# A change to a kernel

A Trainium2 kernel in raw Bass. Each change is traced through the code before it is run; then its result is given, and at the end why.

## The inputs

The reference program's inputs, by name, type and shape:

~~~text
r_items: int32 [2048]
r_users: int32 [2048]
r_history_users: int32 [2048, 100]
L0_rec_item_table: float32 [12500, 128]
L0_rec_user_table: float32 [62500, 128]
L0_rec_W1: float32 [384, 1024]
L0_rec_b1: float32 [1024]
L0_rec_g1: float32 [1024]
L0_rec_be1: float32 [1024]
L0_rec_a1: float32 [1]
L0_rec_W2: float32 [1024, 512]
L0_rec_b2: float32 [512]
L0_rec_g2: float32 [512]
L0_rec_be2: float32 [512]
L0_rec_a2: float32 [1]
L0_rec_W3: float32 [512, 1]
L0_rec_b3: float32 [1]
~~~

## The kernel

This version passes the check below. Parts that the changes do not touch are left out, as marked.

~~~python
from contextlib import ExitStack
import concourse.bass as bass
from concourse import mybir
P = 128
F32 = mybir.dt.float32
I32 = mybir.dt.int32
ALU = mybir.AluOpType
ACT = mybir.ActivationFunctionType
AX_X = mybir.AxisListType.X
GROUP = 4
GROUPS = 4
RING = GROUP * GROUPS
MIN_SLOTS = 20
TOP = 8
END_PARTS = ((0, 2), (2, 1), (3, 1))
OWN_SLOTS = 5
DICE_EPS = 0.001
BN_EPS = 1e-05
CHUNK = 256
FILLERS = (10, 5)
def recommender_kernel(nc, items, users, history, item_table, user_table, W1, b1, g1, be1, a1,
                       W2, b2, g2, be2, a2, W3, b3, out):
    B, HIST = history.shape
    N_ITEM, D = item_table.shape
    N_USER = user_table.shape[0]
    D_IN, D1 = W1.shape
    D2 = W2.shape[1]
    TILES = B // P
    KX, M1, M2 = D_IN // P, D1 // P, D2 // P
    spans = [(0, P), (P, P)] + [(b, CHUNK) for b in range(CHUNK, B, CHUNK)]
    N_SPANS = len(spans)
    NARROW = 2
    DIRECT = 4
    QUARTER = 4 * P
    Z_DVE = 2
    FIRST = 2 * P
    EARLY = 8
    LOW, HIGH = HIST // 2, HIST - MIN_SLOTS
    BINS = HIGH - LOW + 1
    LAST, LAST_ITEM = N_USER - 1, N_ITEM - 1
    SLOTS = TILES * HIST
    COLS = SLOTS + HIST + 2 * RING
    PAIRS = SLOTS // GROUP + TILES + 1
    assert D == P and D_IN == 3 * P and B % CHUNK == 0 and TILES * P == B
    assert CHUNK == 2 * P and N_USER % 2 == 0 and BINS * TILES <= 512 and 2 * TILES * TILES <= 512
    with ExitStack() as ctx:
        def sb(name, shape, dt=F32):
            return ctx.enter_context(nc.sbuf_tensor(name, shape, dt))
        def sem(name):
            return ctx.enter_context(nc.semaphore(name))
        h1 = sb("h1", [P, M1, B])
        w1 = sb("w1", [P, KX, D1])
        w2 = sb("w2", [P, M1, D2])
        wide = sb("wide", [P, 4 * B])
        work = sb("work", [P, 3 * M1 * CHUNK])
        WHOSE, OUT = HIST, HIST + 2
        ROW = HIST + 4
        people = wide[:, 0:TILES * ROW].rearrange("p (t x) -> p t x", x=ROW)
        at = TILES * ROW
        own_rows = [wide[:, at + i * TILES * D:at + (i + 1) * TILES * D].rearrange("p (s d) -> p s d", d=D) for i in range(2)]
        at += 2 * TILES * D
        slot_no = wide[:, at:at + COLS]
        at += COLS
        own_places = [room.rearrange("p (s b) -> p s b", b=P)
                      for room in (wide[:, at:at + OWN_SLOTS * P], work[:, 3 * M1 * CHUNK - OWN_SLOTS * P:3 * M1 * CHUNK])]
        assert at + OWN_SLOTS * P <= 4 * B
        n_idx = TILES * HIST
        assert 2 * M1 == TILES
        places = h1[:, :, B - 2 * P:B].rearrange("p m (j b) -> p m j b", b=P)
        assert n_idx <= B - 2 * P
        hist_raw = h1[:, 0, 0:n_idx].bitcast(I32)
        hist_fix = h1[:, 1, 0:n_idx]
        is_last = h1[:, 2, 0:n_idx]
        hist_low = h1[:, 3, 0:n_idx]
        bin_ranks = h1[:, 4, 0:BINS * TILES]
        slot_part = h1[:, 5, 0:TILES * TILES]
        reached = h1[:, 6, 0:BINS * TILES]
        stream = work[:, 0:COLS].bitcast(I32)
        raw = work[:, COLS:COLS + GROUP * PAIRS]
        score = work[:, COLS + GROUP * PAIRS:COLS + 2 * GROUP * PAIRS]
        assert COLS + 2 * GROUP * PAIRS <= 3 * M1 * CHUNK
        h2 = wide[:, 0:M2 * B].rearrange("p (m b) -> p m b", m=M2)
        dev = [work[:, i * M1 * CHUNK:(i + 1) * M1 * CHUNK] for i in range(3)]
        gate = h1.rearrange("p m b -> p (m b)")[:, 0:TILES * D2].rearrange("p (t f) -> p t f", f=D2)
        zw = h1.rearrange("p m b -> p (m b)")[:, TILES * D2:2 * TILES * D2].rearrange("p (m b) -> p m b", m=M2)
        assert 2 * TILES * D2 <= M1 * B
        back = w1.rearrange("p k n -> p (k n)")[:, 4 * CHUNK:4 * CHUNK + TILES * P].rearrange("p (t b) -> p t b", b=P)
        assert 4 * CHUNK + TILES * P <= KX * D1
        col_tree = w1.rearrange("p k n -> p (k n)")[:, 0:4 * CHUNK]
        ids_raw = sb("ids_raw", [P, 2 * TILES], I32)
        ids_fix = sb("ids_fix", [P, 2 * TILES])
        ids_far = sb("ids_far", [P, 2 * TILES])
        ids_upto = sb("ids_upto", [P, 2 * TILES])
        goes_on = sb("goes_on", [P, 2 * TILES])
        own_sum = sb("own_sum", [P, 2 * TILES])
        own_idx = sb("own_idx", [P, 2 * TILES], I32)
        next_row = sb("next_row", [P, 2, D])
        next_idx = sb("next_idx", [P, 2], I32)
        lasts_row = sb("lasts_row", [P, TILES])
        rank_row = sb("rank_row", [P, TILES])
        rank_sb = sb("rank_sb", [P, TILES])
        more_places = [sb(f"more_places{i}", [P, P]) for i in range(2)]
        own_rank = sb("own_rank", [P, 2, TILES])
        most_f = sb("most_f", [1, 2])
        more = sb("more", [1, 2], I32)
        half_no = sb("half_no", [P, 1])
        last_no = sb("last_no", [P, 1])
        bin_no = sb("bin_no", [P, BINS])
        col_no = sb("col_no", [P, P])
        tile_floor = sb("tile_floor", [P, TILES])
        not_after = sb("not_after", [P, TILES, TILES])
        not_before = sb("not_before", [P, P])
        bin_rows = sb("bin_rows", [P, BINS])
        bin_ends = sb("bin_ends", [P, BINS])
        bin_base = sb("bin_base", [P, BINS])
        whose = sb("whose", [P, TILES, 2])
        fewest = sb("fewest", [P, TILES])
        fewest_no = sb("fewest_no", [P, TILES])
        left = sb("left", [P, TILES])
        slots = sb("slots", [P, TILES])
        tile_slots = sb("tile_slots", [P, TILES], I32)
        ends_f = sb("ends_f", [P, TILES + 1])
        ends = sb("ends", [P, TILES + 1], I32)
        top = sb("top", [P, TOP])
        slot_idx = sb("slot_idx", [P, RING], I32)
        rows = sb("rows", [P, RING, D])
        dev_sq = rows.rearrange("p j d -> p (j d)")
        assert RING * D >= M1 * CHUNK
        prod = sb("prod", [P, GROUP, D])
        scaled = sb("scaled", [P, GROUP, D])
        ranked = sb("ranked", [P, 2, ROW])
        own = sb("own", [P, 2, D])
        last_row = sb("last_row", [P, D])
        last_item = sb("last_item", [P, D])
        last_prod = sb("last_prod", [P, D])
        last_score = sb("last_score", [P, 1])
        last_weight = sb("last_weight", [P, 1])
        last_scaled = sb("last_scaled", [P, D])
        both_T = sb("both_T", [P, 2 * P])
        pooled_T = sb("pooled_T", [P, P])
        ident = sb("ident", [P, P])
        mean_of1 = sb("mean_of1", [P, P])
        ones = sb("ones", [P, P])
        n_par = 3 * M1 + 4 * M2
        par_rows = sb("par_rows", [n_par, P])
        par = sb("par", [P, n_par])
        alphas = sb("alphas", [P, 2])
        rest = sb("rest", [P, 2])
        over = sb("over", [P, 2])
        bias3 = sb("bias3", [P, 1])
        stats1 = sb("stats1", [P, M1, TILES, 6])
        stats2 = sb("stats2", [P, M2, N_SPANS - 1, 6])
        mv = sb("mv", [P, M1, 2])
        mv_end = sb("mv_end", [P, M1, 2])
        bn_v = sb("bn_v", [P, M1])
        bn_s = sb("bn_s", [P, M1])
        bn_r = sb("bn_r", [P, M1])
        bn_m = sb("bn_m", [P, M1])
        scale1 = sb("scale1", [P, M1])
        shift1 = sb("shift1", [P, M1])
        scale2 = sb("scale2", [P, M2])
        shift2 = sb("shift2", [P, M2])
        col_sum = sb("col_sum", [P, CHUNK])
        sq_sum = sb("sq_sum", [P, CHUNK])
        var_eps = sb("var_eps", [P, 1])
        root = [sb(f"root{i}", [P, CHUNK]) for i in range(2)]
        stats3 = sb("stats3", [P, TILES, 6])
        mv3 = sb("mv3", [P, TILES, 2])
        var2 = sb("var2", [P, TILES])
        root2 = sb("root2", [P, TILES])
        inv2 = sb("inv2", [P, TILES])
        guess = sb("guess", [P, TILES - EARLY])
        minus_arg = sb("minus_arg", [P, TILES])
        y_sum = sb("y_sum", [P, TILES])
        root_dry = sb("root_dry", [P, 1])
        at_place = sb("at_place", [P, TILES, TILES])
        y_placed = sb("y_placed", [P, TILES, TILES])
        y_out = sb("y_out", [P, TILES])
        b1c, g1c, be1c = (par[:, i * M1:(i + 1) * M1] for i in range(3))
        b2c, g2c, be2c, w3c = (par[:, 3 * M1 + i * M2:3 * M1 + (i + 1) * M2] for i in range(4))
        ps = ctx.enter_context(nc.psum_tensor("ps", [P, 8, 512], F32))
        most_ps = ps[0:1, 0, 0:2 * P].rearrange("p (i b) -> p i b", b=P)
        bins_ps = ps[:, 2, 0:BINS]
        before_ps = ps[:, 2, 64:64 + BINS]
        ids_neg = ps[:, 1, 0:2 * TILES]
        ids_slot = ps[:, 1, 32:32 + 2 * TILES]
        ids_in = ps[:, 1, 64:64 + 2 * TILES]
        lasts = ps[:, 1, 96:96 + TILES]
        lasts_cut = ps[:, 1, 112:112 + TILES]
        rank = ps[:, 0, 2 * P:2 * P + TILES]
        rank_bins = ps[:, 1, 144:144 + TILES]
        same = ps[:, 1, 256:512].rearrange("p (t u) -> p t u", u=TILES)
        own_slots = [ps[:, 3, i * TILES * TILES:(i + 1) * TILES * TILES].rearrange("p (s t) -> p s t", t=TILES) for i in range(2)]
        hist_sign = [ps[:, 4 + 2 * i:6 + 2 * i, :].rearrange("p a f -> p (a f)")[:, 0:n_idx // 2] for i in range(2)]
        in_bin = ps[:, 4, 0:BINS * TILES].rearrange("p (c t) -> p c t", t=TILES)
        rows_ps = ps[:, 6, 0:ROW]
        own_ps = ps[:, 7, 0:2 * D]
        filler_ps = ps[:, 7, 3 * P:4 * P]
        par_ps = ps[:, 2, 256:256 + n_par]
        pooled_ps = ps[:, 1, 0:P]
        l1_ps = ps[:, 2:4, :].rearrange("p a (m b) -> p (a m) b", b=P)
        user_now = ps[:, 4, 0:D]
        turn_ps = ps[:, 5, 0:2 * P]
        l2_ps = [ps[:, 2 * i:2 * i + 2, :].rearrange("p a (m b) -> p (a m) b", b=CHUNK) for i in range(2)]
        idle_ps = ps[:, 0, 0:P]
        avg_ps = [ps[:, 4 + 3 * i, 0:CHUNK] for i in range(2)]
        inv_ps = [ps[:, 5, i * CHUNK:(i + 1) * CHUNK] for i in range(2)]
        var_ps = ps[:, 6, 0:CHUNK]
        counted_ps = [ps[:, i, :] for i in range(3)]
        turned_ps = [ps[:, 3 + i, :] for i in range(2)]
        y_ps = ps[:, 0, 0:TILES]
        weighted_ps = [ps[:, 5 + i, :] for i in range(3)]
        ids_loaded = sem("ids_loaded")
        hist_loaded = [sem(f"hist_loaded{i}") for i in range(2)]
        par_loaded = sem("par_loaded")
        alphas_loaded = sem("alphas_loaded")
        last_loaded = sem("last_loaded")
        w1_loaded = sem("w1_loaded")
        w2_loaded = sem("w2_loaded")
        consts_made = sem("consts_made")
        prep = sem("prep")
        slots_counted = sem("slots_counted")
        most_turned = sem("most_turned")
        most_ready = sem("most_ready")
        own_found = sem("own_found")
        next_found = [sem(f"next_found{i}") for i in range(2)]
        own_moved = [sem(f"own_moved{i}") for i in range(2)]
        own_landed = [sem(f"own_landed{i}") for i in range(2)]
        own_ranked = sem("own_ranked")
        dried = sem("dried")
        signs_made = sem("signs_made")
        hist_fixed = sem("hist_fixed")
        keys_low = sem("keys_low")
        keys_fixed = sem("keys_fixed")
        flags_set = sem("flags_set")
        bins_counted = sem("bins_counted")
        bins_summed = sem("bins_summed")
        places_found = sem("places_found")
        more_found = [sem(f"more_found{i}") for i in range(2)]
        more_used = [sem(f"more_used{i}") for i in range(2)]
        own_places_found = [sem(f"own_places_found{i}") for i in range(2)]
        whose_kept = sem("whose_kept")
        plan_ready = sem("plan_ready")
        par_turned = sem("par_turned")
        par_ready = sem("par_ready")
        own_placed = [sem(f"own_placed{i}") for i in range(2)]
        rows_placed = sem("rows_placed")
        tile_kept = sem("tile_kept")
        slot_no_made = sem("slot_no_made")
        turned = sem("turned")
        both_kept = sem("both_kept")
        top_found = sem("top_found")
        keys_cut = sem("keys_cut")
        sorted_out = sem("sorted_out")
        idx_ready = sem("idx_ready")
        landed = [sem(f"landed{j}") for j in range(RING)]
        arrived = sem("arrived")
        stream_over = sem("stream_over")
        user_set = sem("user_set")
        item_set = sem("item_set")
        user_kept = sem("user_kept")
        last_dotted = sem("last_dotted")
        last_weighed = sem("last_weighed")
        last_ready = sem("last_ready")
        multiplied = sem("multiplied")
        dotted = sem("dotted")
        scored = sem("scored")
        slot_scaled = sem("slot_scaled")
        rows_free = sem("rows_free")
        end_scaled = sem("end_scaled")
        end_multiplied = sem("end_multiplied")
        end_dotted = sem("end_dotted")
        end_scored = sem("end_scored")
        slot_summed = sem("slot_summed")
        pooled = sem("pooled")
        pooled_kept = sem("pooled_kept")
        l1_done = sem("l1_done")
        l1_kept = sem("l1_kept")
        stats_done = sem("stats_done")
        passed = sem("passed")
        aggregated = [sem(f"aggregated{n}") for n in (1, 2)]
        bn_rooted = [sem(f"bn_rooted{n}") for n in (1, 2)]
        bn_step = [sem(f"bn_step{n}") for n in (1, 2)]
        bn_ready = [sem(f"bn_ready{n}") for n in (1, 2)]
        normed_act = sem("normed_act")
        normed_other = sem("normed_other")
        normed_first = sem("normed_first")
        col_step = sem("col_step")
        col_summed = sem("col_summed")
        avg_ready = sem("avg_ready")
        dev_ready = sem("dev_ready")
        squared = sem("squared")
        sq_step = sem("sq_step")
        sq_summed = sem("sq_summed")
        var_ready = sem("var_ready")
        rooted = sem("rooted")
        inverted = sem("inverted")
        arg_ready = sem("arg_ready")
        gated = sem("gated")
        dice_done = sem("dice_done")
        l2_done = sem("l2_done")
        l2_kept = sem("l2_kept")
        l2_stats_done = sem("l2_stats_done")
        z_normed = sem("z_normed")
        z_first = sem("z_first")
        z_turned = sem("z_turned")
        z_weighted = sem("z_weighted")
        z_for_count = sem("z_for_count")
        z_counted = sem("z_counted")
        zw_pool = sem("zw_pool")
        guessed = sem("guessed")
        var2_ready = sem("var2_ready")
        rooted2 = sem("rooted2")
        inv2_step = sem("inv2_step")
        arg2_ready = sem("arg2_ready")
        gated2 = sem("gated2")
        y_summed = sem("y_summed")
        backs_made = sem("backs_made")
        y_moved = sem("y_moved")
        y_home = sem("y_home")
        y_kept = sem("y_kept")
        stored = sem("stored")
        N_CONSTS = 16
        N_FIRST, N_IDENT = 3, 5
        def hold(eng, semaphore, value):
            if not isinstance(value, int):
                eng.wait_ge(semaphore, value)
                eng.sem_inc(passed, 1)
            elif value > 0:
                eng.wait_ge(semaphore, value)
        def end_of(eng, t):
            return eng.value_load(ends[0:1, t + 1:t + 2], min_val=MIN_SLOTS * (t + 1), max_val=HIST * (t + 1))
        def more_of(eng, i):
            return eng.value_load(more[0:1, i:i + 1], min_val=1, max_val=TILES - OWN_SLOTS)
        def chunk(c):
            return slice(spans[c][0], spans[c][0] + spans[c][1])
        def tiles_of(c):
            return range(spans[c][0] // P, (spans[c][0] + spans[c][1]) // P)
        def dev_of(c):
            return dev[c % 3][:, 0:M1 * spans[c][1]]
        def by_block(flat, m):
            return flat.rearrange("p (m b) -> p m b", m=m)
        def stats_of(c):
            return () if c == 0 else (0, slice(0, CHUNK)) if c == 1 else (c - 1, chunk(c))
        def by_other(c):
            return range(3, M1) if c == 0 else range(0, M1) if c in (2, 4) else range(5, M1) if c == 3 else range(M1 - 2, M1)
        def others(c):
            return sum(len(by_other(x)) for x in range(1, c + 1))
# ... lines 349 to 373 left out
        def _(pool):
# ... lines 375 to 385 left out
            nc.gpsimd.memset(ones[:, :], 1.0).then_inc(consts_made, 1)
            nc.gpsimd.iota(bin_no[:, :], [[1, BINS]], base=LOW, channel_multiplier=0,
                           allow_small_or_imprecise_dtypes=True).then_inc(consts_made, 1)
            nc.gpsimd.memset(not_before[:, :], -1.0).then_inc(consts_made, 1)
# ... lines 390 to 405 left out
            def gather_own(i, of, idx):
                nc.gpsimd.indirect_dma_start(of, None, (user_table, item_table)[i],
                                             bass.IndirectOffsetOnAxis(idx, 0)).then_inc(own_landed[i], 16)
# ... lines 409 to 413 left out
            for i in range(2):
                with pool.Fori(0, more_of(pool, i)) as s:
                    hold(pool, own_moved[i], s + 1)
                    nc.gpsimd.tensor_copy(next_idx[:, i:i + 1], own_idx[:, bass.ds(s + (i * TILES + OWN_SLOTS), 1)]).then_inc(next_found[i], 1)
                    hold(pool, next_found[i], s + 1)
                    gather_own(i, next_row[:, i, :], next_idx[:, i:i + 1])
            def gather(q, j):
                s = q * GROUP + j
                nc.gpsimd.indirect_dma_start(rows[:, s, :], None, user_table,
                                             bass.IndirectOffsetOnAxis(slot_idx[:, s:s + 1], 0)).then_inc(landed[s], 16)
            def relay(q, count):
                for j in range(GROUP):
                    pool.wait_ge(landed[q * GROUP + j], count)
                    pool.sem_inc(arrived, 1)
# ... lines 428 to 435 left out
            assert RING == 16
            with pool.Fori(1, rings) as r:
                for q in range(GROUPS):
                    hold(pool, idx_ready, GROUPS * r + (q + 1))
# ... lines 440 to 450 left out
            def normalise(c):
                for k in by_other(c):
                    nc.gpsimd.tensor_scalar(h1[:, k, chunk(c)], h1[:, k, chunk(c)], scale1[:, k:k + 1],
                                            shift1[:, k:k + 1], ALU.mult, ALU.add).then_inc(normed_other, 1)
# ... lines 455 to 477 left out
        def _(dve):
# ... lines 479 to 497 left out
            def find_own(i, c, n, at):
                square = [P, TILES, TILES]
                nc.vector.tensor_tensor(own_slots[i], ids_slot[:, c].unsqueeze(1).to_broadcast(square),
                                        col_no[:, 0:TILES].unsqueeze(2).to_broadcast(square), ALU.is_equal).then_inc(prep, 1)
                dve.wait_ge(prep, at + 1)
                by_slot = slot_part.rearrange("p (s t) -> p s t", t=TILES)
                nc.vector.tensor_tensor(by_slot, own_slots[i], ids_fix[:, c].unsqueeze(1).to_broadcast(square), ALU.mult).then_inc(prep, 1)
                dve.wait_ge(prep, at + 2)
                nc.vector.tensor_reduce(own_sum[:, c], by_slot, AX_X, ALU.add).then_inc(prep, 1)
                dve.wait_ge(prep, at + 3)
                nc.vector.tensor_copy(own_idx[:, c], own_sum[:, c]).then_inc(own_found, 1)
# ... lines 509 to 529 left out
            dve.wait_ge(prep, 20)
            nc.vector.tensor_tensor(in_bin, lasts_cut.unsqueeze(1).to_broadcast([P, BINS, TILES]),
                                    bin_no[:, :].unsqueeze(2).to_broadcast([P, BINS, TILES]), ALU.is_equal).then_inc(prep, 1)
            dve.wait_ge(prep, 21)
            nc.vector.tensor_reduce(bin_rows[:, :], in_bin, AX_X, ALU.add).then_inc(bins_counted, 1)
# ... lines 535 to 542 left out
            dve.wait_ge(bins_summed, 2)
            nc.vector.tensor_tensor_scan(bin_ends[:, :], ones[:, 0:BINS], bins_ps, 0.0, ALU.mult, ALU.add).then_inc(prep, 1)
            dve.wait_ge(prep, 26)
            nc.vector.tensor_tensor(bin_base[:, :], bin_ends[:, :], before_ps, ALU.add).then_inc(prep, 1)
            dve.wait_ge(prep, 27)
            ranks3 = bin_ranks.rearrange("p (t c) -> p t c", c=BINS)
            nc.vector.tensor_tensor(ranks3, in_bin.rearrange("p c t -> p t c"),
                                    bin_base[:, :].unsqueeze(1).to_broadcast([P, TILES, BINS]), ALU.mult).then_inc(prep, 1)
            dve.wait_ge(prep, 28)
            nc.vector.tensor_reduce(rank_bins, ranks3, AX_X, ALU.add).then_inc(prep, 1)
            dve.wait_ge(prep, 29)
            nc.vector.tensor_tensor(rank, rank_bins, rank_row[:, :], ALU.add).then_inc(prep, 1)
            dve.wait_ge(prep, 30)
            def find_places(t, j):
                shape = [P, M1, P]
                nc.vector.scalar_tensor_tensor(places[:, :, j, :],
                                               rank.rearrange("p (m j) -> p m j", j=2)[:, :, j].unsqueeze(2).to_broadcast(shape),
                                               -float(t * P), col_no[:, 0:P].unsqueeze(1).to_broadcast(shape),
                                               ALU.add, ALU.is_equal).then_inc(places_found, 1)
            def find_own_places(i, t):
                shape = [P, OWN_SLOTS, P]
                nc.vector.scalar_tensor_tensor(own_places[i], own_rank[:, i, 0:OWN_SLOTS].unsqueeze(2).to_broadcast(shape),
                                               -float(t * P), col_no[:, 0:P].unsqueeze(1).to_broadcast(shape),
                                               ALU.add, ALU.is_equal).then_inc(own_places_found[i], 1)
                with dve.Fori(0, own_more[i]) as s:
                    hold(dve, more_used[i], own_more[i] * t + s + 1)
                    nc.vector.scalar_tensor_tensor(more_places[i][:, :], own_rank[:, i, bass.ds(s + OWN_SLOTS, 1)].to_broadcast([P, P]),
                                                   -float(t * P), col_no[:, 0:P],
                                                   ALU.add, ALU.is_equal).then_inc(more_found[i], 1)
# ... lines 572 to 581 left out
            def find_top(t, before):
                hold(dve, keys_cut, before)
                nc.vector.max(top[:, :], ranked[:, t % 2, 0:HIST]).then_inc(top_found, 1)
            def hand_top(col, before):
                hold(dve, top_found, before + 1)
                nc.vector.tensor_scalar(stream[:, bass.ds(col, TOP)], top[:, :], -1.0, float(LAST), ALU.mult, ALU.add).then_inc(sorted_out, 1)
            def cut_top(t, before):
                hold(dve, sorted_out, before + 1)
                of = ranked[:, t % 2, 0:HIST]
                nc.vector.match_replace(of, top[:, :], of, 0.0).then_inc(keys_cut, 1)
# ... lines 592 to 604 left out
            dve.wait_ge(prep, 33)
            by_tile = reached.rearrange("p (t c) -> p t c", c=BINS)
            nc.vector.tensor_tensor(by_tile, bin_ends[:, :].unsqueeze(1).to_broadcast([P, TILES, BINS]),
                                    tile_floor[:, :].unsqueeze(2).to_broadcast([P, TILES, BINS]), ALU.is_le).then_inc(prep, 1)
            dve.wait_ge(prep, 34)
            nc.vector.tensor_reduce(fewest[:, :], by_tile, AX_X, ALU.add).then_inc(prep, 1)
# ... lines 611 to 622 left out
            def slots_of(t):
                return dve.value_load(tile_slots[0:1, t:t + 1], min_val=MIN_SLOTS, max_val=HIST)
            def rounds_of(slots):
                return (slots + (TOP - 1)) >> 3
            begin = [0, slots_of(0)]
            first_rounds = rounds_of(begin[1])
            with dve.Fori(RING // TOP, first_rounds) as r:
                find_top(0, r)
                hand_top(r * TOP, r)
# ... lines 632 to 647 left out
            def layer1_stats(t):
                dve.wait_ge(l1_kept, M1 * (t + 1))
                for m in range(M1):
                    nc.vector.bn_stats(stats1[:, m, t, :], h1[:, m, t * P:(t + 1) * P]).then_inc(stats_done, 1)
# ... lines 652 to 672 left out
            def weigh_end(g, t, bound):
                for i, (j, n) in enumerate(END_PARTS):
                    hold(dve, arrived, g * GROUP + (j + n))
                    part = bass.ds(g * GROUP + (t * GROUP + j), n)
                    nc.vector.tensor_tensor(prod[:, j:j + n, :], rows[:, bass.ds((g & (GROUPS - 1)) * GROUP + j, n), :],
                                            user_now.unsqueeze(1).to_broadcast([P, n, D]), ALU.mult).then_inc(end_multiplied, 1)
                    dve.wait_ge(end_multiplied, i + 1)
                    nc.vector.tensor_reduce(raw[:, part], prod[:, j:j + n, :], AX_X, ALU.add).then_inc(end_dotted, 1)
                    dve.wait_ge(end_dotted, i + 1)
                    nc.vector.scalar_tensor_tensor(score[:, part], slot_no[:, bass.ds(g * GROUP + j, n)], bound, raw[:, part],
                                                   ALU.is_lt, ALU.mult).then_inc(end_scored, 1)
            sorted_before = [first_rounds]
            for t in range(TILES):
# ... lines 686 to 718 left out
                def group(r):
                    if isinstance(r, int) and not t:
                        return r
                    return (dve.snap(r + g0) if t else r).with_bounds(max_val=HIST * (t + 1) // GROUP - 1)
                from_begin = ends_f[:, t:t + 1]
                if last:
# ... lines 725 to 733 left out
                    nc.vector.tensor_tensor(means, means, b1c.unsqueeze(2).to_broadcast([P, M1, 2]), ALU.subtract).then_inc(bn_step[0], 1)
                    with dve.Fori(GROUPS, g1 - g0) as r:
                        weigh(group(r), t, ALU.is_ge, from_begin, True)
                else:
# ... lines 738 to 742 left out
                    if t == 0:
                        take_parameters()
                    with dve.Fori(2, rounds) as r:
                        weigh(group(r), t, ALU.is_ge, from_begin, True, r)
                    with dve.Fori(rounds, g1 - g0) as r:
                        weigh(group(r), t, ALU.is_ge, from_begin, True)
                if t + 2 < TILES:
# ... lines 750 to 789 left out
            def center(c):
                w = spans[c][1]
                dve.wait_ge(avg_ready, c + 1)
                if c >= 3:
                    dve.wait_ge(dice_done, 2 * (c - 2))
                nc.vector.tensor_tensor(by_block(dev_of(c), M1), h1[:, :, chunk(c)],
                                        avg_ps[c % 2][:, 0:w].unsqueeze(1).to_broadcast([P, M1, w]),
                                        ALU.subtract).then_inc(dev_ready, 1)
# ... lines 798 to 826 left out
            def invert(c):
                w = spans[c][1]
                dve.wait_ge(rooted, c + 1)
                nc.vector.reciprocal(inv_ps[c % 2][:, 0:w], root[c % 2][:, 0:w]).then_inc(inverted, 1)
            def scale(c):
                w = spans[c][1]
                dve.wait_ge(inverted, c + 1)
                nc.vector.tensor_tensor(by_block(dev_of(c), M1), by_block(dev_of(c), M1),
                                        inv_ps[c % 2][:, 0:w].unsqueeze(1).to_broadcast([P, M1, w]),
                                        ALU.mult).then_inc(arg_ready, 1)
            def mix(c):
                dve.wait_ge(gated, c + 1)
                if c == 0:
                    dve.wait_ge(par_ready, 6)
                for half in (slice(0, 4), slice(4, M1)):
                    nc.vector.scalar_tensor_tensor(h1[:, half, chunk(c)], by_block(dev_of(c), M1)[:, half, :], over[:, 0:1],
                                                   h1[:, half, chunk(c)], ALU.add, ALU.mult).then_inc(dice_done, 1)
            def count_chunk(c):
                at, users_at = stats_of(c)
                dve.wait_ge(l2_kept, M2 * (c + 1))
                for k in range(M2):
                    nc.vector.bn_stats(stats2[:, k, at, :], h2[:, k, users_at]).then_inc(l2_stats_done, 1)
# ... lines 849 to 901 left out
            def count(t):
                dve.wait_ge(z_for_count, t + 1)
                nc.vector.bn_stats(stats3[:, t, :], counted_ps[t % 3]).then_inc(z_counted, 1)
            def aggregate(t):
                dve.wait_ge(z_counted, t + 1)
                nc.vector.bn_aggr(mv3[:, t, :], stats3[:, t, :]).then_inc(bn_step[1], 1)
            def spread(of):
                dve.wait_ge(bn_step[1], M2 + 3 + of.stop)
                nc.vector.tensor_scalar(var2[:, of], mv3[:, of, 1], float(D2), D2 * DICE_EPS,
                                        ALU.mult, ALU.add).then_inc(var2_ready, 1)
            def make_args(of, before):
                dve.wait_ge(inv2_step, before)
                nc.vector.scalar_tensor_tensor(minus_arg[:, of], mv3[:, of, 0], -1.0, inv2[:, of],
                                               ALU.mult, ALU.mult).then_inc(arg2_ready, 1)
            def invert_root(of):
                y, v, x = inv2[:, of], var2[:, of], guess[:, :]
                dve.wait_ge(var2_ready, 2)
                nc.vector.tensor_scalar(y.bitcast(I32), v.bitcast(I32), -0.5, float(0x5f3759df), ALU.mult, ALU.add).then_inc(guessed, 1)
                for i in range(3):
                    dve.wait_ge(guessed, 3 * i + 1)
                    nc.vector.tensor_tensor(x, y, y, ALU.mult).then_inc(guessed, 1)
                    dve.wait_ge(guessed, 3 * i + 2)
                    nc.vector.scalar_tensor_tensor(x, x, -0.5, v, ALU.mult, ALU.mult).then_inc(guessed, 1)
                    dve.wait_ge(guessed, 3 * i + 3)
                    nc.vector.scalar_tensor_tensor(y, x, 1.5, y, ALU.add, ALU.mult).then_inc(guessed if i < 2 else inv2_step, 1)
            def sum_up(t):
                dve.wait_ge(gated2, t + 1)
                dve.wait_ge(z_weighted, t + 1)
                nc.vector.scalar_tensor_tensor(gate[:, t, :], gate[:, t, :], over[:, 1:2], weighted_ps[t % 3],
                                               ALU.add, ALU.mult, accum_out=y_sum[:, t:t + 1]).then_inc(y_summed, 1)
# ... lines 932 to 954 left out
        def _(act):
# ... lines 956 to 973 left out
            def keep_rows(t):
                act.wait_ge(rows_placed, t + 1)
                if t >= 2:
                    act.wait_ge(user_kept, t - 1)
                    act.wait_ge(item_set, t - 1)
                nc.scalar.activation(ranked[:, t % 2, :], rows_ps, ACT.Copy).then_inc(tile_kept, 1)
                nc.scalar.activation(whose[:, t, :], rows_ps[:, WHOSE:WHOSE + 2], ACT.Copy).then_inc(whose_kept, 1)
            keep_rows(0)
            act.wait_ge(most_ready, 1)
            for i in range(2):
                with act.Fori(0, more_of(act, i)) as s:
                    hold(act, own_landed[i], s * 16 + (OWN_SLOTS + 1) * 16)
                    nc.scalar.activation(own_rows[i][:, bass.ds(s + OWN_SLOTS, 1), :], next_row[:, i, :], ACT.Copy).then_inc(own_moved[i], 1)
# ... lines 987 to 990 left out
            def keep_layer1(t, first):
                act.wait_ge(l1_done, 2 * t + first // 4 + 1)
                if t == TILES - 1:
                    act.wait_ge(stats_done, M1 * t + first + 4)
                for m in range(first, first + 4):
                    nc.scalar.activation(h1[:, m, t * P:(t + 1) * P], l1_ps[:, m, :], ACT.Identity,
                                         bias=b1c[:, m:m + 1]).then_inc(l1_kept, 1)
            def scale_rows(g, t, after):
                by_slot = t == TILES - 1 and after is end_scaled
                if not by_slot:
                    hold(act, scored, g + (t + 1))
                for j in range(GROUP):
                    if by_slot:
                        act.wait_ge(end_scored, END_PARTS.index(max(part for part in END_PARTS if part[0] <= j)) + 1)
                    hold(act, slot_summed, g * GROUP + (t * GROUP + j - GROUP + 1 + GROUP))
                    nc.scalar.activation(scaled[:, j, :], rows[:, bass.ds((g & (GROUPS - 1)) * GROUP + j, 1), :], ACT.Copy,
                                         scale=score[:, bass.ds(g * GROUP + (t * GROUP + j), 1)]).then_inc(
                                             slot_scaled if j < GROUP - 1 else after, 1)
            for t in range(TILES):
# ... lines 1010 to 1016 left out
                for i in range(3):
# ... lines 1018 to 1021 left out
                    elif t:
                        keep_layer1(t - 1, 4 * i - 4)
                with act.Fori(g0 + 3, g1) as g:
                    scale_rows(g, t, rows_free)
                if t + 2 < TILES:
# ... lines 1027 to 1039 left out
            def normalise(c):
                for k in range(M1):
                    if k not in by_other(c):
                        nc.scalar.activation(h1[:, k, chunk(c)], h1[:, k, chunk(c)], ACT.Identity,
                                             bias=shift1[:, k:k + 1], scale=scale1[:, k:k + 1]).then_inc(normed_act, 1)
            def take_root(c):
                w = spans[c][1]
                act.wait_ge(var_ready, c + 1)
                if c >= 2:
                    act.wait_ge(inverted, c - 1)
                nc.scalar.activation(root[c % 2][:, 0:w], var_ps[:, 0:w], ACT.Sqrt, bias=var_eps[:, 0:1]).then_inc(rooted, 1)
            def square(c):
                if c:
                    act.wait_ge(sq_summed, c)
                else:
                    act.wait_ge(stream_over, 1)
                act.wait_ge(dev_ready, c + 1)
                nc.scalar.activation(dev_sq[:, 0:M1 * spans[c][1]], dev_of(c), ACT.Square).then_inc(squared, 1)
            def open_gate(c):
                act.wait_ge(arg_ready, c + 1)
                nc.scalar.activation(dev_of(c), dev_of(c), ACT.Sigmoid).then_inc(gated, 1)
            def keep_layer2(c):
                w = spans[c][1]
                for k in range(M2):
                    act.wait_ge(l2_done, 2 * c + k // 2 + 1)
                    nc.scalar.activation(h2[:, k, chunk(c)], l2_ps[c % 2][:, k, 0:w], ACT.Identity,
                                         bias=b2c[:, k:k + 1], scale=rest[:, 0:1]).then_inc(l2_kept, 1)
            normalise(0)
            normalise(1)
            square(0)
            normalise(3)
            take_root(0)
            square(1)
            open_gate(0)
            take_root(1)
            square(2)
            open_gate(1)
            take_root(2)
            keep_layer2(0)
            open_gate(2)
            for c in range(3, N_SPANS):
                square(c)
                keep_layer2(c - 2)
                take_root(c)
                if c + 2 < N_SPANS:
                    normalise(c + 2)
                open_gate(c)
            keep_layer2(N_SPANS - 2)
            keep_layer2(N_SPANS - 1)
            act.wait_ge(aggregated[1], 1)
            nc.scalar.activation(bn_s[:, 0:M2], bn_v[:, 0:M2], ACT.Sqrt).then_inc(bn_rooted[1], 1)
            act.wait_ge(bn_ready[1], 1)
            def normalise_z(k, of):
                nc.scalar.activation(h2[:, k, of], h2[:, k, of], ACT.Identity, bias=shift2[:, k:k + 1],
                                     scale=scale2[:, k:k + 1]).then_inc(z_normed, 1)
            for k in range(Z_DVE, M2):
                normalise_z(k, slice(0, FIRST))
            for k in range(M2):
                normalise_z(k, slice(FIRST, QUARTER))
            for q in range(1, B // QUARTER):
                for k in range(M2):
                    normalise_z(k, slice(q * QUARTER, (q + 1) * QUARTER))
                if q == B // QUARTER - 2:
                    act.wait_ge(var2_ready, 1)
                    nc.scalar.activation(root2[:, 0:EARLY], var2[:, 0:EARLY], ACT.Sqrt).then_inc(rooted2, 1)
            for t in range(TILES):
                if t == 0 or t == EARLY:
                    act.wait_ge(arg2_ready, 1 if t == 0 else 2)
                act.wait_ge(z_turned, t + 1)
                nc.scalar.activation(gate[:, t, :], turned_ps[t % 2], ACT.Sigmoid, bias=minus_arg[:, t:t + 1],
                                     scale=inv2[:, t:t + 1]).then_inc(gated2, 1)
        @block.tensor
        def _(pe):
            pe.wait_ge(consts_made, N_IDENT)
            pe.wait_ge(slots_counted, 1)
            for i in range(2):
                upto = ids_upto[:, (i + 1) * TILES - 1:(i + 1) * TILES]
                mm = nc.tensor.transpose(most_ps[:, i, :], upto, ident[:, :])
            mm.then_inc(most_turned, 1)
            pe.wait_ge(consts_made, N_CONSTS)
            def warm_up(count):
                for _ in range(count):
                    nc.tensor.matmul(filler_ps, ident[:, :], not_before[:, :], start=True, stop=True)
            pe.wait_ge(hist_fixed, 2)
            warm_up(FILLERS[0])
            pe.wait_ge(bins_counted, 1)
            nc.tensor.matmul(bins_ps, ones[:, :], bin_rows[:, :], start=True, stop=True).then_inc(bins_summed, 1)
            nc.tensor.matmul(before_ps, not_before[:, :], bin_rows[:, :], start=True, stop=True).then_inc(bins_summed, 1)
            warm_up(FILLERS[1])
            def place_keys(t, j):
                pe.wait_ge(places_found, 2 * t + 1 + j)
                if j == 0 and t:
                    pe.wait_ge(tile_kept, t)
                    pe.wait_ge(whose_kept, t)
                for m in range(M1):
                    mm = nc.tensor.matmul(rows_ps, places[:, m, j, :], people[:, 2 * m + j, :],
                                          start=(j == 0 and m == 0), stop=(j == 1 and m == M1 - 1), skip_group_check=True)
                if j == 1:
                    mm.then_inc(rows_placed, 1)
            def place_own(i, t):
                pe.wait_ge(own_places_found[i], t + 1)
                if t == 0:
                    hold(pe, own_moved[i], own_more[i] + 1)
                elif i == 0:
                    pe.wait_ge(user_kept, t)
                    pe.wait_ge(item_set, t)
                of = own_ps[:, i * D:(i + 1) * D]
                def first(s):
                    return nc.tensor.matmul(of, own_places[i][:, s, :], own_rows[i][:, s, :], start=(i == 0 and s == 0),
                                            stop=(i == 1 and s == OWN_SLOTS - 1), skip_group_check=True)
                first(0)
                with pe.Fori(0, own_more[i]) as s:
                    hold(pe, more_found[i], own_more[i] * t + s + 1)
                    nc.tensor.matmul(of, more_places[i][:, :], own_rows[i][:, bass.ds(s + OWN_SLOTS, 1), :], start=False, stop=False,
                                     skip_group_check=True).then_inc(more_used[i], 1)
                for s in range(1, OWN_SLOTS):
                    mm = first(s)
                mm.then_inc(own_placed[i], 1)
            for used in more_used:
                pe.sem_inc(used, 1)
            pe.wait_ge(keys_fixed, 2)
            pe.wait_ge(flags_set, 2)
            place_keys(0, 0)
            place_keys(0, 1)
            own_more = [more_of(pe, i) for i in range(2)]
            place_own(0, 0)
            pe.wait_ge(par_loaded, 16 * 7)
            nc.tensor.transpose(par_ps, par_rows[:, :], ident[0:n_par, 0:n_par]).then_inc(par_turned, 1)
            place_keys(1, 0)
            place_keys(1, 1)
            place_own(1, 0)
            pe.wait_ge(w1_loaded, 16)
            pe.wait_ge(plan_ready, 1)
            begin = [0]
            pe.sem_inc(slot_summed, GROUP)
            def keep_busy(count):
                for _ in range(count):
                    nc.tensor.matmul(idle_ps, ident[:, :], ident[:, :], start=True, stop=True)
            def layer1_own(t, blocks):
                if blocks.start == 0:
                    pe.wait_ge(both_kept, t + 1)
                if t:
                    pe.wait_ge(l1_kept, M1 * (t - 1) + blocks.stop)
                for m in blocks:
                    for k, of in ((0, P), (2, 0)):
                        nc.tensor.matmul(l1_ps[:, m, :], w1[:, k, m * P:(m + 1) * P], both_T[:, of:of + P],
                                         start=(k == 0 and m == blocks.start), stop=False, skip_group_check=True)
            def layer1_pooled(t):
                pe.wait_ge(pooled_kept, t + 1)
                for m in range(M1):
                    mm = nc.tensor.matmul(l1_ps[:, m, :], w1[:, 1, m * P:(m + 1) * P], pooled_T[:, :],
                                          start=False, stop=True, skip_group_check=True)
                    if m % 4 == 3:
                        mm.then_inc(l1_done, 1)
            def add_rows(g, t, end):
                for j in range(GROUP):
                    if j < GROUP - 1:
                        hold(pe, slot_scaled, g * (GROUP - 1) + (t * (GROUP - 1) + j + 1))
                    elif end:
                        pe.wait_ge(end_scaled, t + 1)
                    else:
                        hold(pe, rows_free, g + 1)
                    nc.tensor.matmul(pooled_ps, scaled[:, j, :], ident[:, :], start=False, stop=False,
                                     skip_group_check=True).then_inc(slot_summed, 1)
            for t in range(TILES):
                begin.append(end_of(pe, t))
                g0, g1 = begin[t] >> 2 if t else 0, begin[t + 1] >> 2
                pe.wait_ge(last_ready, t + 1)
                if t:
                    pe.wait_ge(pooled_kept, t)
                nc.tensor.matmul(pooled_ps, last_scaled[:, :], ident[:, :], start=True, stop=False,
                                 skip_group_check=True)
                add_rows(g0, t, False)
                pe.wait_ge(user_kept, t + 1)
                pe.wait_ge(item_set, t + 1)
                if t:
                    pe.wait_ge(both_kept, t)
                nc.tensor.transpose(turn_ps[:, 0:P], own[:, 0, :], ident[:, :])
                nc.tensor.transpose(turn_ps[:, P:2 * P], own[:, 1, :], ident[:, :]).then_inc(turned, 1)
                if t + 1 < TILES:
                    place_own(0, t + 1)
                if t:
                    layer1_pooled(t - 1)
                add_rows(g0 + 1, t, False)
                if t + 1 < TILES:
                    place_own(1, t + 1)
                if t + 2 < TILES:
                    place_keys(t + 2, 0)
                add_rows(g0 + 2, t, False)
                layer1_own(t, range(0, 4))
                add_rows(g0 + 3, t, False)
                layer1_own(t, range(4, M1))
                with pe.Fori(g0 + 4, g1) as g:
                    add_rows(g, t, False)
                if t + 2 < TILES:
                    place_keys(t + 2, 1)
                if t == TILES - 1:
                    keep_busy(8)
                add_rows(g1, t, True)
                pe.wait_ge(slot_summed, g1 * GROUP + (t * GROUP + 2 * GROUP))
                pe.sem_inc(pooled, 1)
            layer1_pooled(TILES - 1)
            keep_busy(12)
            pe.wait_ge(w2_loaded, 16)
            pe.wait_ge(slot_no_made, 3)
            pe.wait_ge(l1_kept, M1 * TILES)
            def product(c, o):
                w = spans[c][1]
                if o == 0 and c >= 2:
                    pe.wait_ge(l2_kept, M2 * (c - 1))
                for k in range(M1):
                    if o == 0 and k % 4 == 0:
                        pe.wait_ge(dice_done, 2 * c + k // 4 + 1)
                    mm = nc.tensor.matmul(l2_ps[c % 2][:, o, 0:w], w2[:, k, o * P:(o + 1) * P], h1[:, k, chunk(c)],
                                          start=(k == 0), stop=(k == M1 - 1))
                if o % 2:
                    mm.then_inc(l2_done, 1)
            def average(c, blocks):
                w = spans[c][1]
                if c >= 2:
                    pe.wait_ge(dev_ready, c - 1)
                for k in blocks:
                    if k in by_other(c):
                        pe.wait_ge(normed_other if c else normed_first, (others(c - 1) if c else 0) + k - by_other(c).start + 1)
                    else:
                        pe.wait_ge(normed_act, sum(M1 - len(by_other(x)) for x in range(c)) + k + 1)
                    mm = nc.tensor.matmul(avg_ps[c % 2][:, 0:w], mean_of1[:, :], h1[:, k, chunk(c)],
                                          start=(k == 0), stop=(k == M1 - 1))
                if blocks.stop == M1:
                    mm.then_inc(avg_ready, 1)
            def average_sum(c):
                pe.wait_ge(dev_ready, c - 1)
                pe.wait_ge(col_summed, c - DIRECT + 1)
                nc.tensor.matmul(avg_ps[c % 2][:, 0:spans[c][1]], mean_of1[:, :], col_sum[:, 0:spans[c][1]],
                                 start=True, stop=True).then_inc(avg_ready, 1)
            def variance(c):
                w = spans[c][1]
                if c:
                    pe.wait_ge(rooted, c)
                pe.wait_ge(sq_summed, c + 1)
                nc.tensor.matmul(var_ps[:, 0:w], ones[:, :], sq_sum[:, 0:w], start=True, stop=True).then_inc(var_ready, 1)
            average(0, range(M1))
            average(1, range(M1))
            average(2, range(0, 5))
            variance(0)
            average(2, range(5, M1))
            average(3, range(M1))
            variance(1)
            for o in range(M2):
                product(0, o)
            variance(2)
            for o in range(M2):
                product(1, o)
            for c in range(2, N_SPANS):
                product(c, 0)
                if c + 1 < N_SPANS:
                    variance(c + 1)
                product(c, 1)
                if c + 2 < N_SPANS:
                    average_sum(c + 2)
                product(c, 2)
                product(c, 3)
            def turn_to_count(t):
                if t * P == FIRST:
                    pe.wait_ge(z_normed, 2 * M2 - Z_DVE)
                elif t % (QUARTER // P) == 0:
                    pe.wait_ge(z_normed, (M2 * (t * P // QUARTER + 1) if t else 0) + M2 - Z_DVE)
                if t >= 3:
                    pe.wait_ge(z_counted, t - 2)
                for k in range(M2):
                    mm = nc.tensor.transpose(counted_ps[t % 3][:, k * P:(k + 1) * P], h2[:, k, t * P:(t + 1) * P], ident[:, :])
                mm.then_inc(z_for_count, 1)
            def turn(t):
                if t >= 2:
                    pe.wait_ge(gated2, t - 1)
                for k in range(M2):
                    mm = nc.tensor.transpose(turned_ps[t % 2][:, k * P:(k + 1) * P], h2[:, k, t * P:(t + 1) * P], ident[:, :])
                mm.then_inc(z_turned, 1)
            def turn_weighted(t):
                pe.wait_ge(zw_pool, M2 * (t * P // QUARTER + 1))
                if t >= 3:
                    pe.wait_ge(y_summed, t - 2)
                for k in range(M2):
                    mm = nc.tensor.transpose(weighted_ps[t % 3][:, k * P:(k + 1) * P], zw[:, k, t * P:(t + 1) * P], ident[:, :])
                mm.then_inc(z_weighted, 1)
            HOME = 8
            def move_home(t):
                pe.wait_ge(y_moved, t + 1)
                mm = nc.tensor.matmul(y_ps, back[:, t, :], y_placed[:, t, :], start=(t == 0), stop=(t == TILES - 1),
                                      skip_group_check=True)
                if t == TILES - 1:
                    mm.then_inc(y_home, 1)
            pe.wait_ge(l2_kept, M2 * N_SPANS)
            pe.wait_ge(z_first, Z_DVE)
            for t in range(TILES - 4):
                turn_to_count(t)
            turn(0)
            turn(1)
            for t in range(3):
                turn_weighted(t)
            for t in range(TILES - 4, TILES):
                turn_to_count(t)
            for t in range(2, TILES):
                turn(t)
                if t >= 6:
                    turn_weighted(t - 3)
                if t == HOME:
                    pe.wait_ge(backs_made, 2 * TILES)
                    pe.wait_ge(z_counted, TILES)
                if t >= HOME:
                    move_home(t - HOME)
            for t in range(TILES - 3, TILES):
                turn_weighted(t)
            for t in range(TILES - HOME, TILES):
                move_home(t)
_INS = ['r_items', 'r_users', 'r_history_users', 'L0_rec_item_table', 'L0_rec_user_table', 'L0_rec_W1', 'L0_rec_b1',
        'L0_rec_g1', 'L0_rec_be1', 'L0_rec_a1', 'L0_rec_W2', 'L0_rec_b2', 'L0_rec_g2', 'L0_rec_be2', 'L0_rec_a2',
        'L0_rec_W3', 'L0_rec_b3']
_OUTS = [((2048, 1), 'float32')]
def kernel(**inputs):
    import numpy as _np
    import concourse.bacc as _bacc
    from concourse import mybir as _mybir
    from concourse.bass_utils import run_bass_kernel_spmd as _run
    nc = _bacc.Bacc("TRN2", target_bir_lowering=False, num_devices=1)
    arrays, args = {}, []
    for name in _INS:
        a = _np.ascontiguousarray(inputs[name])
        arrays[f"in_{name}_dram"] = a
        args.append(nc.dram_tensor(f"in_{name}_dram", a.shape, _mybir.dt.from_np(a.dtype), kind="ExternalInput").ap())
    for i, (shape, dtype) in enumerate(_OUTS):
        dt = _mybir.dt.from_np(_np.dtype(dtype))
        args.append(nc.dram_tensor(f"out_{i}_dram", shape, dt, kind="ExternalOutput").ap())
    recommender_kernel(nc, *args)
    r = _run(nc, [arrays], core_ids=[0])
    got = tuple(r.results[0][f"out_{i}_dram"] for i in range(len(_OUTS)))
    return got[0]
~~~

## The check

Each version is built for the chip and then run in the instruction-level simulator with its race detector on. The run must end, and the outputs must be finite and agree with the reference within bounds. A version can fail by a data race, a semaphore race, a deadlock, NaN or inf, wrong values, a read of memory that it has not written, or a refusal by the build. The simulator fills memory that was never written with NaN and refuses most reads of bytes that still belong to an earlier tile. The race detector takes semaphore waits and drains, with what follows from them, as order. Queue order serves between TensorE's matmuls and transposes, except in the row-tile case below; on another engine it does not order a compute instruction's write after an earlier compute instruction's read, whatever the distance. It also counts as data races, when nothing orders them, two engines on one PSUM bank and 32-partition quadrant, reads included; two matmuls from different row tiles of one tiling mode into one bank and quadrant; and two Pool instructions in which different Q7 cores both read or both write the same 16 partitions, the cores being counted from each operand's start partition. A wait on an engine's compute instruction covers its earlier compute instructions. Most reads of SBUF or PSUM bytes last written under another tensor's name are refused, padding included.

## Change 1, to the kernel above

~~~diff
--- before.py
+++ after.py
@@ -1201,9 +1201,14 @@
                         hold(pe, rows_free, g + 1)
                     nc.tensor.matmul(pooled_ps, scaled[:, j, :], ident[:, :], start=False, stop=False,
                                      skip_group_check=True).then_inc(slot_summed, 1)
+            BETWEEN = 4
+            IN_LOOP = 10
             for t in range(TILES):
                 begin.append(end_of(pe, t))
                 g0, g1 = begin[t] >> 2 if t else 0, begin[t + 1] >> 2
+                if t == 0:
+                    with pe.Fori(0, 10):
+                        keep_busy(4)
                 pe.wait_ge(last_ready, t + 1)
                 if t:
                     pe.wait_ge(pooled_kept, t)
@@ -1227,12 +1232,16 @@
                     place_keys(t + 2, 0)
                 add_rows(g0 + 2, t, False)
                 layer1_own(t, range(0, 4))
+                keep_busy(BETWEEN)
                 add_rows(g0 + 3, t, False)
                 layer1_own(t, range(4, M1))
+                keep_busy(BETWEEN)
                 with pe.Fori(g0 + 4, g1) as g:
                     add_rows(g, t, False)
+                    keep_busy(IN_LOOP)
                 if t + 2 < TILES:
                     place_keys(t + 2, 1)
+                    keep_busy(BETWEEN)
                 if t == TILES - 1:
                     keep_busy(8)
                 add_rows(g1, t, True)
~~~

### Trace

1. Hunks in order.
   - Constants `BETWEEN = 4` and `IN_LOOP = 10` are added.
   - At `t == 0`, `pe.Fori(0, 10)` around `keep_busy(4)` adds 40 matmuls before `last_ready`.
   - `keep_busy(4)` is added after each half of `layer1_own`.
   - `keep_busy(10)` is added to each trip of the PE group loop.
   - `keep_busy(4)` is added after `place_keys(t + 2, 1)`.
   - Every added matmul reads `ident` and writes `idle_ps = ps[:, 0, 0:P]`: bank 0, bytes 0 to 511, all four quadrants. No semaphore is touched.

2. Operands. `ident[:, :]` is [128,128] fp32 in SBUF on both sides, and the output is 128 fp32 columns in one bank. PE already transposes with `ident` after `pe.wait_ge(consts_made, N_IDENT)`, so the bytes are written. The operands are legal.

3. Do the fillers damage an open accumulation? `start=True` clears the bits of bank 0 only. `pooled_ps` is bank 1, `l1_ps` banks 2 and 3, `turn_ps` bank 5, `rows_ps` bank 6 and `own_ps` bank 7. No open group lies in bank 0, so no sum is lost.

4. What else lives in bank 0? `most_ps` is columns 0:256, the early transposes; whether its reader is finished lies in omitted lines. `rank = ps[:, 0, 2 * P:2 * P + TILES]` is columns 256:272 with TILES = 16. The fillers write columns 0:128, so the rank values survive. The bank and quadrants are the same, however, and the check counts that as a conflict, reads included.

5. Who reads `rank`, and until when? `find_places(t, j)` on DVE reads `rank.rearrange("p (m j) -> p m j", j=2)` straight from PSUM and increments `places_found`. `places` has only the two halves j = 0, 1, reused by every t. So `find_places(t, j)` cannot overwrite a half before PE has consumed the previous tile's half. The reads are therefore spread over the stream: PE takes (2,0) and (2,1) at t = 0, (3,0) and (3,1) at t = 1, and (15,0) and (15,1) at t = 13.

6. Was the old `keep_busy(8)` safe? It runs at t = 15. PE has by then passed `place_keys(15, 1)`, which waits `places_found` >= 2*15+1+1 = 32, the last of 32 reads of `rank`. That wait orders the old filler after all of them.

7. First trip, t = 0. PE passes `place_keys(2, 0)` at `places_found` >= 5. Next come `keep_busy(4)`, `keep_busy(4)`, and ten fillers per trip from g = 4. Only afterwards does `place_keys(2, 1)` wait for 6. Does another chain place `find_places(2, 1)` before the fillers? The call sites are left out. A chain exists through `scored`, ACT and `slot_scaled` if DVE issued the read before the group in question, so this tile alone does not settle it.

8. Middle handover. `place_keys(2, 1)` increments `rows_placed` to 3, and the new `keep_busy(4)` follows it with no increment. Tile 3's halves can be written only after those matmuls, so `find_places(3, 0)` comes after `place_keys(2, 1)` or at least after the half it frees. No filler carries an increment, so DVE can be ordered after one only through a later PE increment such as `slot_summed`.

9. Could such a chain separate every read from the fillers on both sides? ACT waits `slot_summed` before reusing `scaled`, then raises `rows_free`. The ring has GROUPS = 4 groups, so a gather for group a needs the rows of group a-4 freed, and DVE's weighing of a waits for `arrived`. This ties DVE only to PE work about five groups back. In the other direction, PE's group a waits for DVE's score of a. Take a DVE read between groups 20 and 21: it is tied after fillers near group 15 and before the filler that follows group 21. Fillers after groups 16 to 20 are tied neither way. With ten fillers in every trip, a read inside the stream always finds such a window.

10. Last trips. At t = 13 the reads for (15, ·) still face fillers. At t = 14 and 15 no reads remain, so those fillers are ordered by the wait for 32. The added matmuls wait for nothing new from other engines and remove no wait, so no deadlock follows.

11. Weighing. The Trainium skill states that a TensorE write and a VectorE read on one bank and quadrant collide even at disjoint columns. The fillers in bank 0 during t = 0 to 13 overlap DVE's reads of `rank`, and nothing orders them. The exact DVE positions are unseen, but reuse of `places` forces the reads into the stream. The forecast is a data race by PSUM bank conflict.

Verdict before the run: it fails with a data race (chance of passing: 4 in 100).

### Result

The version failed with a data race.

~~~text
PsumBankConflict: PSUM bank conflict (core 0): DVE READ(ps) and the earlier PE WRITE(ps) both use PSUM bank 0, partitions 0-31, and nothing orders them: the earlier instruction is PE instruction #84 and engine DVE is only synchronized with PE instructions through #64.
Prior Instruction I-15241 :  PE Matmult out=[dt.float32@ps_set:[[4096, 128], [1, 128]]] in=[dt.float32@ident_set:[[128, 128], [1, 128]], dt.float32@ident_set:[[128, 128], [1, 128]]] start_tensor_calc=True stop_tensor_calc=True tile_size=(128, 128) tile_position=(0, 0) 
Current Instruction I-797 : DVE TensorScalarPtr wait:S[rows_placed]>=2 out=[dt.float32@h1_set+1792:[[16384, 128], [2048, 8], [1, 128]]] in=[dt.float32@ps_set+256:[[4096, 128], [2, 8], [0, 128]], -256, dt.float32@col_no_set:[[128, 128], [0, 8], [1, 128]]] op0=AluOpType.add reverse0=False op1=AluOpType.is_equal reverse1=False apply_transpose=False is_tensor_scalar_addr=False is_scalar_tensor_tensor=True is_tensor_tensor_scan=False negate_second_output=False  update:S[places_found]++1
~~~

## Trying a fix

Steps 4, 5 and 11 found it. I-797 reads `rank` at `ps+256` with scalar -256 into `h1+1792`: `find_places(2, 0)`, ordered only through PE #64. PE #84 is a 128-column `ident` filler in bank 0. Moving `rank` to SBUF separates every such pair.

~~~diff
--- before.py
+++ after.py
@@ -188,5 +188,5 @@
         lasts = ps[:, 1, 96:96 + TILES]
         lasts_cut = ps[:, 1, 112:112 + TILES]
-        rank = ps[:, 0, 2 * P:2 * P + TILES]
+        rank = sb("rank_all", [P, TILES])[:, :]
         rank_bins = ps[:, 1, 144:144 + TILES]
         same = ps[:, 1, 256:512].rearrange("p (t u) -> p t u", u=TILES)
~~~

After the patch no printed DVE access to bank 0 remains in the stream, so all fillers may stay. The new tensor takes 64 bytes per partition, its write still precedes its readers through `prep` >= 30, and VectorE may read two SBUF inputs that both start at partition 0. The risk is a left-out line: a use of `rank` tied to PSUM, or the reader of `most_ps` not ordered before the fillers. PE's wait for `bins_counted` likely covers that reader. Chance of passing: 88 in 100.

The patched version passed the check.

The run confirms that with `rank` in SBUF no race, wrong value or refusal remains; the patched version was not run on a chip. The patch cures the fault: DVE no longer touches the fillers' bank when it finds places. It keeps every filler and adds no wait, at the price of a small SBUF tensor. The forecast's view of the `most_ps` reader was a guess at left-out lines; the run shows no race there.

## Why change 1 failed

The deciding rule stands in the check and on the Trainium skill's PSUM page: two engines must not be on one bank and quadrant at once, whatever the columns. Before the change, the wait for `places_found` >= 32 in `place_keys(15, 1)` kept both `keep_busy(8)` and `keep_busy(12)` behind the last `find_places` read. By that page a chip would be harmed when the accesses overlap: `PSUM_COLLISION` and wrong read data. Not run on a chip.

The trace in hindsight. The forecast was right. Steps 4 and 5 decided it: shared bank 0, and DVE reading `rank` from PSUM again for each tile.

The reported filler was missed. It belongs to the `Fori(0, 10)` loop, the only new fillers that come before PE's wait for `places_found` >= 5. Step 7 begins its trip at `place_keys(2, 0)` and never tests that loop against the read that hit it.

Step 9 is false in "a read inside the stream always finds such a window": `find_places(2, 0)` precedes every `BETWEEN` and `IN_LOOP` filler through the wait for 5. For (15, 0) step 10 is false as to the fillers of t = 13: `place_keys(15, 0)` waits for 31 and precedes every one of them. So step 11's "nothing orders them" is too broad.

Steps 8 to 11 rest on left-out DVE call sites. The failing run settles that this read waits for `rows_placed` >= 2, which PE raises in `place_keys(1, 1)`, ahead of the loop. Whether the later reads also raced with the in-stream fillers stays open; neither run shows it. The patched version has no `rank` in bank 0, so that suspicion is gone there.

To carry over. When dummy matmuls are moved or added on TensorE, list every other engine's access to the PSUM bank and quadrants that they write, whatever the columns, and test each insertion point separately for a chain of waits that orders it against those accesses.
